# A change to a kernel

A Trainium2 kernel in raw Bass. Each change is traced through the code before it is run; then its result is given, and at the end why.

## The inputs

The reference program's inputs, by name, type and shape:

~~~text
L0_attn_input_: float32 [4, 512, 256]
L0_attn_in_proj_w: float32 [2112, 256]
L0_attn_conv1d_weight: float32 [1536, 1, 4]
L0_attn_conv1d_bias: float32 [1536]
L0_attn_z_bias: float32 [512]
L0_attn_D: float32 [64]
L0_attn_out_proj_w: float32 [256, 512]
L0_ffn_Wg1: float32 [8, 256]
L0_ffn_Wg2: float32 [8, 8]
L0_ffn_Wup: float32 [8, 128, 256]
L0_ffn_bup: float32 [8, 128]
L0_ffn_Wdown: float32 [8, 256, 128]
L0_ffn_bdown: float32 [8, 256]
L0_c: float32 [4, 256]
L0_wmod: float32 [256, 1536]
~~~

## The kernel

This version passes the check below. Parts that the changes do not touch are left out, as marked.

~~~python
from contextlib import ExitStack
import concourse.bass as bass
from concourse import mybir
P = 128
BATCH, SEQ, DM = 4, 512, 256
DI, N_HEAD, HEAD, N_GRP, D_STATE = 512, 64, 8, 8, 64
KSIZE = 4
CHUNK = 64
N_EXP, D_EXP = 8, 128
TOK = BATCH * SEQ
N_TILE = TOK // P
TPB = SEQ // P
KD = DM // P
CT_ = DI // P
N_PROJ = 4 * CT_
N_CONV = 3 * CT_
N_IN = 4 * DI + N_HEAD
EPS = 1e-5
RANGE = 60.0
TINY = 1e-30
LEVELS = 8
F32 = mybir.dt.float32
BF16 = mybir.dt.bfloat16
I32 = mybir.dt.int32
ALU = mybir.AluOpType
ACT = mybir.ActivationFunctionType
AX = mybir.AxisListType
C_ID, C_ONE, C_TRI, C_RANK = 0, P, 2 * P, 2 * P + CHUNK
C_ALL = C_RANK + N_EXP * N_EXP
E_MID, E_AB, E_BH, E_AL = 0, P, 2 * P, 3 * P
E_ALL = 4 * P
def program_order():
    steps = [("mod",)]
    steps += [("ln1", b) for b in range(BATCH)]
    steps += [("dt", 0), ("dt", 1)]
    steps += [("softplus",), ("factors", 0), ("factors", 1), ("decays",), ("flag",)]
    steps += [("proj", 0, m) for m in range(N_PROJ)]
    for slot in range(BATCH + 1):
        steps.append(("gates", slot))
        proj = [("proj", slot + 1, m) for m in range(N_PROJ)] if slot + 1 < BATCH else []
        ffn = []
        if slot:
            b = slot - 1
            ffn = [("hid", b), ("gate1", b), ("gate2", b), ("score", b), ("spread", b)]
            ffn += [("up", b, e) for e in range(N_EXP)]
            ffn += [("down", b, i) for i in range(TPB)]
        rest = len(ffn)
        if slot < BATCH:
            for i in range(TPB):
                for n, kind in enumerate(("tr", "state", "y", "z", "out")):
                    steps.append((kind, slot, i))
                    if n < 3 and proj:
                        steps.append(proj.pop(0))
                    if ffn and n < 4:
                        steps.append(ffn.pop(0))
                    if kind == "out":
                        steps.append(("norm", slot, i))
        steps += ffn
        steps += proj
    return steps
def bank_jobs(step, tail):
    kind = step[0]
    ffn = [7, 2, 0, 1, 5, 6] if tail else [7, 2]
    if kind == "mod":
        return {"mod": 7}
    if kind == "ln1":
        return {("hT", step[1], k): (0, 1, 2, 3)[2 * (step[1] % 2) + k] for k in range(KD)}
    if kind == "dt":
        return {("dt", step[1]): 5 + step[1]}
    if kind == "factors":
        return {("E", step[1]): step[1]}
    if kind == "decays":
        return {("D", n): (2, 3, 4, 5)[n] for n in range(4)}
    if kind == "flag":
        return {"flag": 7}
    if kind == "proj":
        return {step: step[2] % 2}
    if kind == "gates":
        return {step: 7}
    if kind == "tr":
        return {("xt",) + step[1:]: 2, ("bt",) + step[1:]: 2,
                ("cb", 0) + step[1:]: 3, ("cb", 1) + step[1:]: 4}
    if kind == "state":
        jobs = {("st", 0) + step[1:]: 3, ("st", 1) + step[1:]: 4}
        if step[2] == TPB - 1:
            del jobs[("st", 1) + step[1:]]
        return jobs
    if kind == "y":
        return {("y", 0) + step[1:]: 5, ("y", 1) + step[1:]: 6}
    if kind == "z":
        return {step: 2}
    if kind == "out":
        return {step: 7}
    if kind == "hid":
        return {("hid", step[1], 0): 7, ("hid", step[1], 1): 2}
    if kind in ("gate1", "gate2"):
        return {step: 7}
    if kind == "spread":
        return {("sT", step[1]): 7, ("s3", step[1]): 2}
    if kind == "up":
        e = step[2]
        return {step: ffn[2 * e % len(ffn)], ("bc",) + step[1:]: ffn[(2 * e + 1) % len(ffn)]}
    if kind == "down":
        return {step: ffn[(3 + step[2]) % len(ffn)]}
    return {}
def adaln_block(nc, x_d, cT_d, wmod_d, win_d, cw_d, cb_d, zb_d, dh_d, wo_d, wg1_d, wg2_d,
                wup_d, bup_d, wdn_d, bdn_d, const_d, early_d, sel_d, gen_d, out_d):
    STEPS = program_order()
    tail_from = max(n for n, s in enumerate(STEPS) if s[0] in ("out", "norm"))
    bank_of, use_no, used = {}, {}, [0] * 8
    for n, step in enumerate(STEPS):
        for job, bank in bank_jobs(step, n > tail_from).items():
            bank_of[job], use_no[job] = bank, used[bank]
            used[bank] += 1
    bank2_before = {}
    n2 = 0
    for n, step in enumerate(STEPS):
        n2 += sum(1 for b in bank_jobs(step, n > tail_from).values() if b == 2)
        if step[0] == "y":
            bank2_before[step[1:]] = n2
    with ExitStack() as ctx:
        def sb(name, shape, dt=F32):
            return ctx.enter_context(nc.sbuf_tensor(name, shape, dt))
        def sem(name):
            return ctx.enter_context(nc.semaphore(name))
        ps = ctx.enter_context(nc.psum_tensor("ps", [P, 8, 512], F32))
        cst = sb("cst", [P, C_ALL])
        win = sb("win", [P, KD, N_IN])
        cw = sb("cw", [P, N_CONV, KSIZE])
        cb = sb("cb", [P, N_CONV])
        zb = sb("zb", [P, CT_])
        dh = sb("dh", [P, N_HEAD])
        wog = sb("wog", [P, CT_, DM])
        wg1 = sb("wg1", [P, KD, N_EXP])
        wg2 = sb("wg2", [N_EXP, N_EXP])
        wup = sb("wup", [P, KD, N_EXP * D_EXP])
        bup = sb("bup", [P, N_EXP])
        wdg = sb("wdg", [P, N_EXP, DM])
        bdg = sb("bdg", [N_EXP, DM])
        sel = sb("sel", [3 * N_EXP, N_EXP, P], BF16)
        identb = sb("identb", [P, P], BF16)
        half = sb("half", [P, 1])
        csb = sb("csb", [P, KD, BATCH])
        csil = sb("csil", [P, KD, BATCH])
        modT = sb("modT", [P, 6 * KD, BATCH])
        gates = sb("gates", [P, 2, DM])
        gsg = sb("gsg", [P, 2, KD, BATCH])
        hT = sb("hT", [P, KD, TOK])
        x1 = sb("x1", [P, 2, TPB, DM])
        conv = sb("conv", [P, 2, N_CONV, SEQ])
        sz = sb("sz", [P, CT_, SEQ])
        dt = sb("dt", [P, N_TILE, N_HEAD])
        fu = sb("fu", [P, N_TILE, N_HEAD])
        fv = sb("fv", [P, N_TILE, N_HEAD])
        fq = sb("fq", [P, N_TILE, N_HEAD])
        dec = sb("dec", [P, N_TILE, 2, N_HEAD // 2])
        flg = sb("flg", [P, 2])
        flsum = sb("flsum", [P, 1])
        flag = sb("flag", [1, 1], I32)
        xtok = sb("xtok", [P, 2, DI])
        xv = sb("xv", [P, 2, DI])
        btok = sb("btok", [P, 2, DI])
        gm = sb("gm", [P, 2, 2, 4 * CHUNK])
        ytok = sb("ytok", [P, 2, DI])
        yT = sb("yT", [P, 2, CT_, P])
        st = sb("st", [P, 4, 4 * CHUNK])
        scr = sb("scr", [P, 2, KD * P])
        xn = sb("xn", [P, 4, DM])
        bns = sb("bns", [P, 2, 6])
        mv = sb("mv", [P, 2, 2])
        rst = sb("rst", [P, 2, 1])
        hs = sb("hs", [P, N_EXP, SEQ])
        lg = sb("lg", [P, TPB, N_EXP])
        top = sb("top", [P, TPB, N_EXP])
        cmp_ = sb("cmp", [P, TPB, N_EXP, N_EXP])
        eq = sb("eq", [P, TPB, N_EXP, N_EXP])
        rank = sb("rank", [P, TPB, N_EXP])
        msum = sb("msum", [P, TPB])
        dl = sb("dl", [P, TPB, N_EXP])
        tl = sb("tl", [P, TPB, N_EXP])
        sc = sb("sc", [P, TPB, N_EXP])
        s3 = sb("s3", [P, TPB, 3, N_EXP], BF16)
        sT = sb("sT", [N_EXP, SEQ])
        th = sT
        s3T = sb("s3T", [3 * N_EXP, SEQ], BF16)
        g_tab = sb("g_tab", [P, 3, P])
        g_fac = sb("g_fac", [P, 2, N_HEAD])
        g_xs = sb("g_xs", [P, DI])
        g_st = sb("g_st", [P, 4 * CHUNK])
        g_dec = sb("g_dec", [P, N_HEAD // 2])
        lent = conv[:, 1].rearrange("p m t -> p (m t)")
        xin = lent[:, 0:N_TILE * DM].rearrange("p (i d) -> p i d", i=N_TILE)
        half_cols = (N_TILE // 2) * N_HEAD
        base = N_TILE * DM
        sp_t, sp_l = (lent[:, base + 1024 * k:base + 1024 * (k + 1)] for k in range(2))
        sp_w = xtok[:, :, :].rearrange("p a c -> p (a c)")
        sp_m = ytok[:, :, :].rearrange("p a c -> p (a c)")
        early = yT[:, 0].rearrange("p m t -> p (m t)")
        sel32 = xv[0:3 * N_EXP, :, :].rearrange("p a c -> p (a c)")
        wmod = hs[:, :, :].rearrange("p e t -> p (e t)")[:, 0:KD * 6 * DM].rearrange("p (k n) -> p k n", k=KD)
        dt_f = dt[:, :, :].rearrange("p i h -> p (i h)")
        fu_f = fu[:, :, :].rearrange("p i h -> p (i h)")
        fv_f = fv[:, :, :].rearrange("p i h -> p (i h)")
        fq_f = fq[:, :, :].rearrange("p i h -> p (i h)")
        ident = cst[:, C_ID:C_ID + P]
        ld_x = [sem(f"ld_x{b}") for b in range(BATCH)]
        names = ["cst", "c", "wmod", "win", "small", "wup", "ffn"]
        ld = {n: sem("ld_" + n) for n in names}
        ld_wo = sem("ld_wo")
        ld_wd = sem("ld_wd")
        ld_bd = sem("ld_bd")
        ld_res = [sem(f"ld_res{k}") for k in range(2)]
        full = [sem(f"bank{k}_full") for k in range(8)]
        consts_made = sem("consts_made")
        consts_cast = sem("consts_cast")
        csil_ready = sem("csil_ready")
        mod_ready = sem("mod_ready")
        diag_ready = sem("diag_ready")
        gates_ready = sem("gates_ready")
        pool_chain = sem("pool_chain")
        dve_chain = sem("dve_chain")
        act_chain = sem("act_chain")
        var_ready = sem("var_ready")
        rstd_ready = sem("rstd_ready")
        xn_ready = sem("xn_ready")
        xn_used = sem("xn_used")
        hT_ready = sem("hT_ready")
        abs_ready = sem("abs_ready")
        relu_ready = sem("relu_ready")
        expt_ready = sem("expt_ready")
        onep_ready = sem("onep_ready")
        ln_ready = sem("ln_ready")
        dt_ready = sem("dt_ready")
        q_ready = sem("q_ready")
        eclip_ready = sem("eclip_ready")
        uv_ready = sem("uv_ready")
        dec_ready = sem("dec_ready")
        clip_counted = sem("clip_counted")
        flag_ready = sem("flag_ready")
        tap0 = sem("tap0_written")
        taps = sem("taps_added")
        silu_done = sem("silu_done")
        xtok_ready = sem("xtok_ready")
        btok_ready = sem("btok_ready")
        gm_ready = sem("gm_ready")
        xv_ready = sem("xv_ready")
        xq_ready = sem("xq_ready")
        st_ready = sem("st_ready")
        yo_done = sem("yo_done")
        lg_ready = sem("lg_ready")
        ytok_ready = sem("ytok_ready")
        yT_ready = sem("yT_ready")
        x1_ready = sem("x1_ready")
        wog_ready = sem("wog_ready")
        wdg_ready = sem("wdg_ready")
        hid_ready = sem("hid_ready")
        th_ready = sem("th_ready")
        dl_ready = sem("dl_ready")
        tl_ready = sem("tl_ready")
        sc_ready = sem("sc_ready")
        sT_ready = sem("sT_ready")
        h_ready = sem("h_ready")
        hs_ready = sem("hs_ready")
        x2_ready = sem("x2_ready")
        g_table = sem("general_table_loaded")
        g_pe = sem("general_tensor_steps")
        g_act = sem("general_scalar_steps")
        g_dve = sem("general_vector_steps")
        stored = [sem(f"stored{k}") for k in range(2)]
        def bank(job):
            return ps[:, bank_of[job], :]
        def wait_bank(eng, job):
            eng.wait_ge(full[bank_of[job]], use_no[job] + 1)
        def done(eng, kind, tiles):
            if tiles > 0:
                where = divmod(tiles - 1, TPB)
                wait_bank(eng, (kind, 1) + where if kind == "y" else (kind,) + where)
        def tile_no(b, i):
            return b * TPB + i
        def chunks_before(b, i):
            return b * (2 * TPB - 1) + 2 * i
        def releases():
            when = {"mod": (mod_ready, 1), "flag": (flag_ready, 1)}
            for b in range(BATCH):
                for k in range(KD):
                    when["hT", b, k] = (hT_ready, KD * b + k + 1)
                    when["hid", b, k] = (hid_ready, KD * b + k + 1)
                for m in range(N_PROJ):
                    when["proj", b, m] = ((taps, 3 * (N_CONV * b + m + 1)) if m < N_CONV
                                          else (silu_done, N_PROJ * b + m + 1))
                when["gate1", b] = (th_ready, b + 1)
                when["gate2", b] = (lg_ready, b + 1)
                when["sT", b] = (sT_ready, 2 * b + 1)
                when["s3", b] = (sT_ready, 2 * b + 2)
                for e in range(N_EXP):
                    when["up", b, e] = (h_ready, N_EXP * b + e + 1)
                    when["bc", b, e] = (hs_ready, N_EXP * b + e + 1)
                for i in range(TPB):
                    n = tile_no(b, i)
                    when["xt", b, i] = (xtok_ready, n + 1)
                    when["bt", b, i] = (btok_ready, n + 1)
                    when["z", b, i] = (yT_ready, n + 1)
                    when["out", b, i] = (x1_ready, n + 1)
                    when["down", b, i] = (x2_ready, n + 1)
                    for a in range(2):
                        when["cb", a, b, i] = (gm_ready, 2 * n + a + 1)
                        when["st", a, b, i] = (st_ready, chunks_before(b, i) + a + 1)
                        when["y", a, b, i] = (ytok_ready, 2 * n + a + 1)
            for b in range(BATCH + 1):
                when["gates", b] = (gates_ready, b + 1)
            for h in range(2):
                when["dt", h] = (relu_ready, h + 1)
                when["E", h] = (clip_counted, h + 1)
            for n in range(4):
                when["D", n] = (dec_ready, 2 * n + 2)
            return when
        when_read = releases()
        before = {}
        for job in bank_of:
            for other in bank_of:
                if bank_of[other] == bank_of[job] and use_no[other] == use_no[job] - 1:
                    before[job] = other
        def wait_bank_free(pe, job):
            if job in before:
                pe.wait_ge(*when_read[before[job]])
        G_PRE = {"pe": 1, "act": 0, "dve": 2}
        G_LEVEL = {"pe": 5, "act": 1, "dve": 7}
        G_FIRST = {"pe": 2, "act": 3, "dve": 2}
        G_OTHER = {"pe": 4, "act": 3, "dve": 7}
        def g_before(engine, n):
            rows, i = divmod(n, TPB)
            tiles_first = rows + (1 if i else 0)
            return (n * (G_PRE[engine] + LEVELS * G_LEVEL[engine]) + tiles_first * G_FIRST[engine]
                    + (n - tiles_first) * G_OTHER[engine])
        g_bank = ps[:, 2, :]
        def general_pe(pe, b, i):
            n = tile_no(b, i)
            p0, a0, d0 = (g_before(e, n) for e in ("pe", "act", "dve"))
            tok = slice(i * P, (i + 1) * P)
            pe.wait_ge(btok_ready, n + 1)
            for j in range(CT_):
                ins = pe.transpose(g_bank[:, j * P:(j + 1) * P], conv[:, b % 2, j, tok], ident)
            ins.then_inc(g_pe, 1)
            p, a, d = p0 + G_PRE["pe"], a0 + G_PRE["act"], d0 + G_PRE["dve"]
            with pe.Fori(0, LEVELS) as lv:
                pe.wait_ge(g_dve, d + lv * G_LEVEL["dve"])
                pe.wait_ge(g_table, 16 * ((LEVELS + 1) * n + 1) + 16 * lv)
                for w in range(2):
                    ins = pe.matmul(g_bank[:, w * N_HEAD:(w + 1) * N_HEAD], g_tab[:, w, :], dt[:, n, :],
                                    start=True, stop=True)
                ins.then_inc(g_pe, 1)
                pe.wait_ge(g_act, a + 1 + lv * G_LEVEL["act"])
                for par in range(2):
                    if par:
                        pe.wait_ge(g_dve, d + 4 + lv * G_LEVEL["dve"])
                    rows = slice(64 * par, 64 * par + 64)
                    for j in range(CT_):
                        ins = pe.matmul(g_bank[:, j * P:(j + 1) * P], conv[rows, b % 2, CT_ + j, tok],
                                        conv[rows, b % 2, 2 * CT_ + j, tok], start=True, stop=True)
                    ins.then_inc(g_pe, 1)
                    pe.wait_ge(g_dve, d + 2 + 3 * par + lv * G_LEVEL["dve"])
                    for j in range(CT_):
                        g = 2 * j + par
                        ins = pe.matmul(g_bank[:, j * 64:(j + 1) * 64], g_gm(n)[:, j * P:(j + 1) * P],
                                        g_xs[:, g * 64:(g + 1) * 64], start=True, stop=True)
                    ins.then_inc(g_pe, 1)
            p, a, d = (p + LEVELS * G_LEVEL["pe"], a + LEVELS * G_LEVEL["act"], d + LEVELS * G_LEVEL["dve"])
            pe.wait_ge(g_dve, d)
            pe.wait_ge(g_table, 16 * (LEVELS + 1) * (n + 1))
            for w in range(3):
                ins = pe.matmul(g_bank[:, w * N_HEAD:(w + 1) * N_HEAD], g_tab[:, w, :], dt[:, n, :],
                                start=True, stop=True)
            ins.then_inc(g_pe, 1)
            pe.wait_ge(g_act, a + 3)
            pe.wait_ge(g_dve, d + 1)
            if i:
                for par in range(2):
                    if par:
                        pe.wait_ge(g_dve, d + 3)
                    rows = slice(64 * par, 64 * par + 64)
                    for j in range(CT_):
                        ins = pe.matmul(g_bank[:, j * 64:(j + 1) * 64], conv[rows, b % 2, 2 * CT_ + j, tok],
                                        g_st[rows, j * 64:(j + 1) * 64], start=True, stop=True)
                    ins.then_inc(g_pe, 1)
                pe.wait_ge(g_dve, d + 5)
            for g in range(N_GRP):
                j, par = g // 2, g % 2
                ins = pe.matmul(ps[64 * par:64 * par + 64, 2, j * 64:(j + 1) * 64],
                                btok[:, n % 2, g * 64:(g + 1) * 64], g_xs[:, g * 64:(g + 1) * 64],
                                start=True, stop=True)
            ins.then_inc(g_pe, 1)
            pe.wait_ge(g_dve, g_before("dve", n + 1))
        def general_act(act, b, i):
            n = tile_no(b, i)
            p0, a0, d0 = (g_before(e, n) for e in ("pe", "act", "dve"))
            p, d = p0 + G_PRE["pe"], d0 + G_PRE["dve"]
            with act.Fori(0, LEVELS) as lv:
                act.wait_ge(g_dve, d + lv * G_LEVEL["dve"])
                act.dma_start(g_tab[:, :, :], g_src[bass.ds(lv, 1)].rearrange("o p w c -> (o p) w c")
                              ).then_inc(g_table, 16)
                act.wait_ge(g_pe, p + 1 + lv * G_LEVEL["pe"])
                act.activation(g_fac[:, :, :].rearrange("p w h -> p (w h)"), g_bank[:, 0:2 * N_HEAD], ACT.Exp,
                               scale=-1.0).then_inc(g_act, 1)
            p, d = p + LEVELS * G_LEVEL["pe"], d + LEVELS * G_LEVEL["dve"]
            act.wait_ge(g_dve, d)
            act.dma_start(g_tab[:, :, :], g_src[LEVELS]).then_inc(g_table, 16)
            act.wait_ge(g_pe, p + 1)
            act.activation(g_fac[:, :, :].rearrange("p w h -> p (w h)"), g_bank[:, 0:2 * N_HEAD], ACT.Exp,
                           scale=-1.0).then_inc(g_act, 1)
            for par in range(2):
                rows = slice(64 * par, 64 * par + 64)
                src = ps[rows, 2, 2 * N_HEAD:3 * N_HEAD].rearrange("p (j a h) -> p a j h", a=2, h=8)[:, par]
                act.activation(g_dec[rows, :].rearrange("p (j h) -> p j h", h=8), src, ACT.Exp,
                               scale=-1.0).then_inc(g_act, 1)
            act.wait_ge(g_dve, g_before("dve", n + 1))
        def general_dve(dve, b, i):
            n = tile_no(b, i)
            p0, a0, d0 = (g_before(e, n) for e in ("pe", "act", "dve"))
            xraw = xv[:, n % 2, :]
            y = ytok[:, n % 2, :]
            def scaled(w):
                return g_fac[:, w, :, None].to_broadcast([P, N_HEAD, HEAD])
            def add_y(par, count):
                yv = y.rearrange("p (j a h d) -> p a j h d", a=2, h=8, d=HEAD)[:, par]
                u = g_fac[:, 1, :].rearrange("p (j a h) -> p a j h", a=2, h=8)[:, par]
                part = scr[:, 0, :].rearrange("p (j h d) -> p j h d", h=8, d=HEAD)
                dve.tensor_tensor(part, g_bank[:, 0:256].rearrange("p (j h d) -> p j h d", h=8, d=HEAD),
                                  u[:, :, :, None].to_broadcast([P, CT_, 8, HEAD]), ALU.mult).then_inc(g_dve, 1)
                dve.wait_ge(g_dve, count + 1)
                y3 = y.rearrange("p (j a c) -> p a j c", a=2, c=64)[:, par]
                dve.tensor_tensor(y3, y3, scr[:, 0, :].rearrange("p (j c) -> p j c", c=64),
                                  ALU.add).then_inc(g_dve, 1)
            dve.wait_ge(ytok_ready, 2 * n + 2)
            dve.wait_ge(g_pe, p0 + 1)
            dve.tensor_copy(xraw, g_bank).then_inc(g_dve, 1)
            dve.memset(y, 0.0).then_inc(g_dve, 1)
            p, a, d = p0 + G_PRE["pe"], a0 + G_PRE["act"], d0 + G_PRE["dve"]
            dve.wait_ge(g_dve, d)
            with dve.Fori(0, LEVELS) as lv:
                ld_, lp = lv * G_LEVEL["dve"], lv * G_LEVEL["pe"]
                dve.wait_ge(g_dve, d + ld_)
                dve.wait_ge(g_act, a + 1 + lv * G_LEVEL["act"])
                dve.tensor_tensor(g_xs[:, :].rearrange("p (h d) -> p h d", d=HEAD),
                                  xraw.rearrange("p (h d) -> p h d", d=HEAD), scaled(0),
                                  ALU.mult).then_inc(g_dve, 1)
                for par in range(2):
                    dve.wait_ge(g_pe, p + 2 + 2 * par + lp)
                    dve.tensor_tensor(g_gm(n).rearrange("p (j s) -> p j s", s=P),
                                      g_bank.rearrange("p (j s) -> p j s", s=P),
                                      g_tab[:, 2:3, :].to_broadcast([P, CT_, P]), ALU.mult).then_inc(g_dve, 1)
                    dve.wait_ge(g_pe, p + 3 + 2 * par + lp)
                    add_y(par, d + 2 + 3 * par + ld_)
            p, a, d = (p + LEVELS * G_LEVEL["pe"], a + LEVELS * G_LEVEL["act"], d + LEVELS * G_LEVEL["dve"])
            dve.wait_ge(g_act, a + 3)
            dve.wait_ge(g_dve, d)
            dve.tensor_tensor(g_xs[:, :].rearrange("p (h d) -> p h d", d=HEAD),
                              xraw.rearrange("p (h d) -> p h d", d=HEAD), scaled(0), ALU.mult).then_inc(g_dve, 1)
            if i:
                for par in range(2):
                    dve.wait_ge(g_pe, p + 2 + par)
                    add_y(par, d + 1 + 2 * par)
                dve.wait_ge(g_pe, p + 4)
                s3v = g_st[:, :].rearrange("p (h d) -> p h d", d=HEAD)
                dve.tensor_tensor(s3v, s3v, g_dec[:, :, None].to_broadcast([P, N_HEAD // 2, HEAD]),
                                  ALU.mult).then_inc(g_dve, 1)
                dve.wait_ge(g_dve, d + 6)
                dve.tensor_tensor(g_st[:, :], g_st[:, :], g_bank[:, 0:256], ALU.add).then_inc(g_dve, 1)
            else:
                dve.wait_ge(g_pe, p + 2)
                dve.tensor_copy(g_st[:, :], g_bank[:, 0:256]).then_inc(g_dve, 1)
            dve.wait_ge(g_dve, g_before("dve", n + 1))
        def g_gm(n):
            return gm[:, n % 2].rearrange("p a c -> p (a c)")
        g_src = gen_d.rearrange("l p (w c) -> l p w c", w=3)
        block = ctx.enter_context(nc.Block())
        @block.sync
        def _(sp):
            xr = x_d.rearrange("b (i p) d -> b p i d", p=P)
            outr = out_d.rearrange("b (i p) d -> b p i d", p=P)
            sp.dma_start(xin[:, 0:TPB, :], xr[0]).then_inc(ld_x[0], 16)
            sp.dma_start(cst[:, :], const_d).then_inc(ld["cst"], 16)
            sp.dma_start(early, early_d).then_inc(ld["cst"], 16)
            sp.dma_start(sel32, sel_d).then_inc(ld["cst"], 16)
            sp.dma_start(csb[:, :, :], cT_d.rearrange("(k p) b -> p k b", p=P)).then_inc(ld["c"], 16)
            for b in range(1, BATCH):
                sp.dma_start(xin[:, b * TPB:(b + 1) * TPB, :], xr[b]).then_inc(ld_x[b], 16)
            wmod_r = wmod_d.rearrange("(k p) n -> p k n", p=P)
            sp.dma_start(wmod, wmod_r).then_inc(ld["wmod"], 16)
            sp.dma_start(win[:, :, :], win_d.rearrange("(k p) n -> p k n", p=P)).then_inc(ld["win"], 16)
            for t, d in ((cw[:, :, :], cw_d), (cb[:, :], cb_d), (zb[:, :], zb_d), (dh[:, :], dh_d)):
                sp.dma_start(t, d).then_inc(ld["small"], 16)
            for t, d in ((wg1[:, :, :], wg1_d.rearrange("(k p) e -> p k e", p=P)), (wg2[:, :], wg2_d),
                         (bup[:, :], bup_d)):
                sp.dma_start(t, d).then_inc(ld["ffn"], 16)
            sp.dma_start(wup[:, :, :], wup_d.rearrange("(k p) n -> p k n", p=P)).then_inc(ld["wup"], 16)
            wo_r = wo_d.rearrange("(j p) n -> p j n", p=P)
            wd_r = wdn_d.rearrange("e p n -> p e n")
            for b in range(BATCH + 1):
                if b < BATCH:
                    if b >= 1:
                        done(sp, "out", TPB * b)
                    sp.dma_start(wog[:, :, :], wo_r).then_inc(ld_wo, 16)
                    if b >= 2:
                        sp.wait_ge(stored[b % 2], 16 * TPB * (b // 2))
                    sp.dma_start(x1[:, b % 2], xr[b]).then_inc(ld_res[b % 2], 16)
                    if b >= 1:
                        done(sp, "down", TPB * b)
                    sp.dma_start(wdg[:, :, :], wd_r).then_inc(ld_wd, 16)
                    sp.dma_start(bdg[:, :], bdn_d).then_inc(ld_bd, 16)
                if b >= 1:
                    for i in range(TPB):
                        sp.wait_ge(x2_ready, tile_no(b - 1, i) + 1)
                        sp.dma_start(outr[b - 1][:, i, :], x1[:, (b - 1) % 2, i, :]).then_inc(
                            stored[(b - 1) % 2], 16)
            for k in range(2):
                sp.wait_ge(stored[k], 16 * TPB * (BATCH // 2))
        @block.gpsimd
        def _(pool):
            chain = [0]
            def link(ins):
                chain[0] += 1
                ins.then_inc(pool_chain, 1)
                pool.wait_ge(pool_chain, chain[0])
            def rstd(n):
                pool.wait_ge(var_ready, n + 1)
                link(pool.tensor_scalar(rst[:, n % 2], mv[:, n % 2, 1:2], EPS, None, ALU.add))
                pool.tensor_tensor(rst[:, n % 2], rst[:, n % 2], half[:, 0:1], ALU.pow).then_inc(rstd_ready, 1)
            pool.memset(half[:, :], -0.5).then_inc(consts_made, 1)
            pool.wait_ge(consts_made, 1)
            for step in STEPS:
                kind = step[0]
                if kind == "ln1":
                    for i in range(TPB):
                        rstd(tile_no(step[1], i))
                elif kind == "tr":
                    b, i = step[1:]
                    n = tile_no(b, i)
                    if i == 0:
                        pool.wait_ge(gates_ready, b + 1)
                        pool.wait_ge(ld_wo, 16 * (b + 1))
                        pool.tensor_tensor(wog[:, :, :], wog[:, :, :],
                                           gates[:, 0:1, :].to_broadcast([P, CT_, DM]),
                                           ALU.mult).then_inc(wog_ready, 1)
                    r = n % 2
                    pool.wait_ge(uv_ready, 4)
# ... lines 546 to 552 left out
                    pool.tensor_tensor(xv[:, r].rearrange("p (h d) -> p h d", d=HEAD), xh,
                                       fv[:, n, :, None].to_broadcast([P, N_HEAD, HEAD]),
                                       ALU.mult).then_inc(xv_ready, 1)
                    pool.wait_ge(xv_ready, n + 1)
                    pool.tensor_tensor(xh, xh, fq[:, n, :, None].to_broadcast([P, N_HEAD, HEAD]),
                                       ALU.mult).then_inc(xq_ready, 1)
                elif kind == "norm":
# ... lines 560 to 571 left out
        def _(act):
            pending = []
            def silu_conv():
                if not pending:
                    return
                b, m = pending.pop()
                act.wait_ge(taps, 3 * (N_CONV * b + m + 1))
                dst = conv[:, b % 2, m, :]
                act.activation(dst, dst, ACT.Silu).then_inc(silu_done, 1)
            out_of_range = [None]
            act.wait_ge(ld["c"], 16)
            act.activation(csil[:, :, :], csb[:, :, :], ACT.Silu).then_inc(csil_ready, 1)
            for step in STEPS:
                kind = step[0]
# ... lines 586 to 615 left out
                elif kind == "decays":
                    for n in range(4):
# ... lines 618 to 620 left out
                        for par in range(2):
                            rows = slice(64 * par, 64 * par + 64)
                            src = ps[rows, bank_of[("D", n)], 0:cnt * N_HEAD].rearrange(
                                "p (i j a h) -> p i j a h", j=CT_, a=2, h=8)[:, :, :, par, :]
                            dst = dec[rows, 8 * h:8 * h + cnt, which, :].rearrange("p i (j h) -> p i j h", h=8)
                            ins = act.activation(dst, src, ACT.Exp, scale=-1.0)
                            ins.then_inc(dec_ready, 1)
                elif kind == "proj":
# ... lines 629 to 647 left out
                    else:
                        silu_conv()
                        if m == N_CONV:
                            act.wait_ge(yT_ready, TPB * b)
                        act.activation(sz[:, m - N_CONV, :], bank(step), ACT.Silu,
                                       bias=zb[:, m - N_CONV:m - N_CONV + 1]).then_inc(silu_done, 1)
                elif kind == "gates":
# ... lines 655 to 662 left out
                elif kind == "tr":
# ... lines 664 to 672 left out
                    if n >= 2:
                        done(act, "y", n - 1)
                    act.activation(btok[:, n % 2, :], bank(("bt", b, i)), ACT.Copy).then_inc(btok_ready, 1)
                elif kind == "y":
                    with act.If(out_of_range[0] > 0):
# ... lines 678 to 703 left out
                elif kind == "up":
                    b, e = step[1:]
                    wait_bank(act, step)
                    if b >= 1 and e == 0:
                        done(act, "down", TPB * b)
                    act.activation(hs[:, e, :], bank(step), ACT.Silu, bias=bup[:, e:e + 1]).then_inc(h_ready, 1)
        @block.vector
        def _(dve):
            chain = [0]
            def link(ins):
                chain[0] += 1
                ins.then_inc(dve_chain, 1)
                dve.wait_ge(dve_chain, chain[0])
            def stats(src, n):
                if n >= 2:
                    dve.wait_ge(xn_ready, n - 1)
                link(dve.bn_stats(bns[:, n % 2, :], src))
                dve.bn_aggr(mv[:, n % 2, :], bns[:, n % 2, :]).then_inc(var_ready, 1)
            def normalize(src, n):
                dve.wait_ge(rstd_ready, n + 1)
                dve.wait_ge(var_ready, n + 1)
                if n >= 4:
                    group, i = divmod(n - 4, TPB)
                    if i < TPB - 1:
                        dve.wait_ge(xn_used, (TPB - 1) * group + i + 1)
                    else:
                        wait_bank(dve, ("hT", group, 1) if group < BATCH else ("hid", group - BATCH, 1))
                dve.tensor_scalar(xn[:, n % 4, :], src, mv[:, n % 2, 0:1], rst[:, n % 2, 0:1],
                                  ALU.subtract, ALU.mult).then_inc(xn_ready, 1)
            out_of_range = [None]
# ... lines 734 to 737 left out
            for step in STEPS:
# ... lines 739 to 786 left out
                elif kind == "factors":
# ... lines 788 to 790 left out
                    dve.wait_ge(dt_ready, 2)
                    dve.tensor_scalar(sp_l[:, s], bank(("E", h)), -RANGE, RANGE, ALU.max,
                                      ALU.min).then_inc(eclip_ready, 1)
                    dve.wait_ge(eclip_ready, h + 1)
# ... lines 795 to 807 left out
                elif kind == "flag":
# ... lines 809 to 814 left out
                    for h in range(2):
                        s = slice(512 * h, 512 * h + 512)
                        fq_h = fq[:, 8 * h:8 * h + 8, :]
                        link(dve.reciprocal(fq_f[:, s], dt_f[:, s]))
                        dve.tensor_tensor(fq_h, fq_h, dh[:, None, :].to_broadcast([P, 8, N_HEAD]),
                                          ALU.mult).then_inc(q_ready, 1)
                elif kind == "proj":
# ... lines 822 to 959 left out
        def _(pe):
            def tile_cols(i):
                return slice(i * P, (i + 1) * P)
# ... lines 963 to 978 left out
            for step in STEPS:
# ... lines 980 to 990 left out
                elif kind == "dt":
# ... lines 992 to 995 left out
                    for i in range(8):
                        n = 8 * h + i
                        pe.wait_ge(hT_ready, KD * (n // TPB + 1))
                        for k in range(KD):
                            ins = pe.matmul(bank(job)[:, i * N_HEAD:(i + 1) * N_HEAD], hT[:, k, tile_cols(n)],
                                            win[:, k, 4 * DI:N_IN], start=(k == 0), stop=(k == KD - 1))
                    ins.then_inc(full[bank_of[job]], 1)
# ... lines 1003 to 1009 left out
                elif kind == "decays":
                    pe.wait_ge(dt_ready, 2)
                    for n in range(4):
# ... lines 1013 to 1018 left out
                        else:
                            pe.matmul(bank(job)[:, 0:cnt], early[:, E_BH:E_BH + P], dt_f[:, lo:lo + cnt],
                                      start=True, stop=False)
                            ins = pe.matmul(bank(job)[:, 0:cnt], early[:, E_AL:E_AL + P],
                                            dt_f[:, lo + N_HEAD:lo + N_HEAD + cnt], start=False, stop=True)
                        ins.then_inc(full[bank_of[job]], 1)
                elif kind == "flag":
# ... lines 1026 to 1051 left out
                elif kind == "tr":
                    b, i = step[1:]
                    pe.wait_ge(silu_done, N_PROJ * b + N_CONV)
                    for job, base in ((("xt", b, i), 0), (("bt", b, i), CT_)):
# ... lines 1056 to 1059 left out
                        if base == 0:
                            for par in range(2):
                                rows = slice(64 * par, 64 * par + 64)
                                job = ("cb", par, b, i)
                                wait_bank_free(pe, job)
                                for j in range(CT_):
                                    for c in range(2):
                                        t = slice(i * P + c * CHUNK, i * P + (c + 1) * CHUNK)
                                        ins = pe.matmul(
                                            ps[64 * c:64 * c + 64, bank_of[job], j * CHUNK:(j + 1) * CHUNK],
                                            conv[rows, b % 2, CT_ + j, t], conv[rows, b % 2, 2 * CT_ + j, t],
                                            start=True, stop=True)
                                ins.then_inc(full[bank_of[job]], 1)
                elif kind == "state":
                    b, i = step[1:]
                    n = tile_no(b, i)
                    pe.wait_ge(btok_ready, n + 1)
                    pe.wait_ge(xv_ready, n + 1)
                    for c in range(2):
                        job = ("st", c, b, i)
                        if job not in bank_of:
                            continue
                        rows = slice(64 * c, 64 * c + 64)
                        wait_bank_free(pe, job)
                        for g in range(N_GRP):
                            j, par = g // 2, g % 2
                            ins = pe.matmul(ps[64 * par:64 * par + 64, bank_of[job], j * CHUNK:(j + 1) * CHUNK],
                                            btok[rows, n % 2, g * 64:(g + 1) * 64],
                                            xv[rows, n % 2, g * 64:(g + 1) * 64], start=True, stop=True)
                        ins.then_inc(full[bank_of[job]], 1)
                elif kind == "y":
# ... lines 1091 to 1096 left out
                    for par in range(2):
                        rows = slice(64 * par, 64 * par + 64)
                        for c in range(2):
                            if i == 0 and c == 0:
# ... lines 1101 to 1103 left out
                            for j in range(CT_):
                                ins = pe.matmul(
                                    ps[64 * c:64 * c + 64, bank_of[("y", par, b, i)], j * CHUNK:(j + 1) * CHUNK],
                                    conv[rows, b % 2, 2 * CT_ + j, t], st[rows, k % 4, j * CHUNK:(j + 1) * CHUNK],
                                    start=(j == 0), stop=False, skip_group_check=True)
                    ins.then_inc(yo_done, 1)
                    pe.wait_ge(yo_done, n + 1)
                    for par in range(2):
                        job = ("y", par, b, i)
                        for c in range(2):
                            rows = slice(64 * c, 64 * c + 64)
                            for j in range(CT_):
                                g = 2 * j + par
                                last = pe.matmul(
                                    ps[rows, bank_of[job], j * CHUNK:(j + 1) * CHUNK],
                                    gm[rows, n % 2, par, j * CHUNK:(j + 1) * CHUNK],
                                    xv[rows, n % 2, g * 64:(g + 1) * 64],
                                    start=(i == 0 and c == 0 and j == 0), stop=True, skip_group_check=True)
                        if par == 0:
# ... lines 1123 to 1206 left out
def _shape_constants():
# ... lines 1208 to 1215 left out
    early[:, E_MID:E_MID + P] = same * (((tt >= mid) & (kk >= mid) & (kk <= tt)) * 1.0
                                    - ((tt < mid) & (kk < mid) & (kk > tt)) * 1.0)
    rows = np.arange(P)[:, None] * np.ones((1, P))
    early[:, E_AB:E_AB + P] = (rows >= mid) & (rows < CHUNK + mid)
    early[:, E_BH:E_BH + P] = rows >= CHUNK + mid
    early[:, E_AL:E_AL + P] = rows < mid
    c[:, C_TRI:C_TRI + CHUNK] = (k % CHUNK) <= np.arange(CHUNK)[None, :]
    s = np.zeros((P, N_EXP, P), np.float32)
# ... lines 1224 to 1248 left out
def kernel(**inputs):
    import numpy as np
    import concourse.bacc as bacc
    from concourse.bass_utils import run_bass_kernel_spmd
    a = {k: np.asarray(v) for k, v in inputs.items()}
    cont = np.ascontiguousarray
    def by_tile(v):
        return cont(np.moveaxis(v.reshape((-1, P) + v.shape[1:]), 0, 1))
    arrays = {
# ... lines 1258 to 1263 left out
        "b_z": by_tile(a["L0_attn_z_bias"]),
        "d_head": cont(np.broadcast_to(a["L0_attn_D"], (P, N_HEAD))),
        "w_out_T": cont(a["L0_attn_out_proj_w"].T),
        "w_g1_T": cont(a["L0_ffn_Wg1"].T),
# ... lines 1268 to 1278 left out
    args = [nc.dram_tensor(n, v.shape, mybir.dt.from_np(v.dtype), kind="ExternalInput").ap()
            for n, v in arrays.items()]
    args.append(nc.dram_tensor("out", (BATCH, SEQ, DM), F32, kind="ExternalOutput").ap())
    adaln_block(nc, *args)
# ... lines 1283 to 1285 left out
~~~

## The check

Each version is built for the chip and then run in the instruction-level simulator with its race detector on. The run must end, and the outputs must be finite and agree with the reference within bounds. A version can fail by a data race, a semaphore race, a deadlock, NaN or inf, wrong values, a read of memory that it has not written, or a refusal by the build. The simulator fills memory that was never written with NaN and refuses most reads of bytes that still belong to an earlier tile. The race detector takes semaphore waits and drains, with what follows from them, as order. Queue order serves between TensorE's matmuls and transposes, except in the row-tile case below; on another engine it does not order a compute instruction's write after an earlier compute instruction's read, whatever the distance. It also counts as data races, when nothing orders them, two engines on one PSUM bank and 32-partition quadrant, reads included; two matmuls from different row tiles of one tiling mode into one bank and quadrant; and two Pool instructions in which different Q7 cores both read or both write the same 16 partitions, the cores being counted from each operand's start partition. A wait on an engine's compute instruction covers its earlier compute instructions. Most reads of SBUF or PSUM bytes last written under another tensor's name are refused, padding included.

## Change 1, to the kernel above

~~~diff
--- before.py
+++ after.py
@@ -16,8 +16,9 @@
 N_CONV = 3 * CT_
 N_IN = 4 * DI + N_HEAD
 EPS = 1e-5
-RANGE = 60.0
+RANGE = 0.5
 TINY = 1e-30
+G_BANK = 2
 LEVELS = 8
 F32 = mybir.dt.float32
 BF16 = mybir.dt.bfloat16
@@ -112,12 +113,13 @@
         for job, bank in bank_jobs(step, n > tail_from).items():
             bank_of[job], use_no[job] = bank, used[bank]
             used[bank] += 1
-    bank2_before = {}
-    n2 = 0
+    g_after = {}
     for n, step in enumerate(STEPS):
-        n2 += sum(1 for b in bank_jobs(step, n > tail_from).values() if b == 2)
+        for job, bank in bank_jobs(step, n > tail_from).items():
+            if bank == G_BANK:
+                last_job = job
         if step[0] == "y":
-            bank2_before[step[1:]] = n2
+            g_after[step[1:]] = last_job
     with ExitStack() as ctx:
         def sb(name, shape, dt=F32):
             return ctx.enter_context(nc.sbuf_tensor(name, shape, dt))
@@ -332,12 +334,12 @@
             tiles_first = rows + (1 if i else 0)
             return (n * (G_PRE[engine] + LEVELS * G_LEVEL[engine]) + tiles_first * G_FIRST[engine]
                     + (n - tiles_first) * G_OTHER[engine])
-        g_bank = ps[:, 2, :]
+        g_bank = ps[:, G_BANK, :]
         def general_pe(pe, b, i):
             n = tile_no(b, i)
             p0, a0, d0 = (g_before(e, n) for e in ("pe", "act", "dve"))
             tok = slice(i * P, (i + 1) * P)
-            pe.wait_ge(btok_ready, n + 1)
+            pe.wait_ge(*when_read[g_after[b, i]])
             for j in range(CT_):
                 ins = pe.transpose(g_bank[:, j * P:(j + 1) * P], conv[:, b % 2, j, tok], ident)
             ins.then_inc(g_pe, 1)
@@ -385,7 +387,7 @@
                 pe.wait_ge(g_dve, d + 5)
             for g in range(N_GRP):
                 j, par = g // 2, g % 2
-                ins = pe.matmul(ps[64 * par:64 * par + 64, 2, j * 64:(j + 1) * 64],
+                ins = pe.matmul(ps[64 * par:64 * par + 64, G_BANK, j * 64:(j + 1) * 64],
                                 btok[:, n % 2, g * 64:(g + 1) * 64], g_xs[:, g * 64:(g + 1) * 64],
                                 start=True, stop=True)
             ins.then_inc(g_pe, 1)
@@ -409,9 +411,10 @@
                            scale=-1.0).then_inc(g_act, 1)
             for par in range(2):
                 rows = slice(64 * par, 64 * par + 64)
-                src = ps[rows, 2, 2 * N_HEAD:3 * N_HEAD].rearrange("p (j a h) -> p a j h", a=2, h=8)[:, par]
+                src = ps[rows, G_BANK, 2 * N_HEAD:3 * N_HEAD].rearrange("p (j a h) -> p a j h", a=2, h=8)[:, par]
                 act.activation(g_dec[rows, :].rearrange("p (j h) -> p j h", h=8), src, ACT.Exp,
                                scale=-1.0).then_inc(g_act, 1)
+            act.preload_act_table(ACT.Silu)
             act.wait_ge(g_dve, g_before("dve", n + 1))
         def general_dve(dve, b, i):
             n = tile_no(b, i)
~~~

### Trace

1. Hunks in order.
 - `RANGE` goes from 60.0 to 0.5. It feeds the clip of `("E", h)` in "factors", and through the count of clipped entries the flag.
 - `G_BANK = 2` is a new constant.
 - `bank2_before` gives way to `g_after`, which maps (b, i) to the last job in bank 2 up to step "y".
 - `g_bank` and two `ps[..., 2, ...]` uses take `G_BANK`, the same number.
 - `general_pe` waits on `when_read[g_after[b, i]]` instead of `btok_ready`.
 - `general_act` gains `act.preload_act_table(ACT.Silu)` before its last wait.

2. What does RANGE = 0.5 do? `tensor_scalar(..., -RANGE, RANGE, ALU.max, ALU.min)` clips sums of dt inside a chunk of 64 to ±0.5. Sums over about 32 softplus values will usually exceed 0.5, so the flag should be nonzero and `act.If(out_of_range[0] > 0)` is taken. The fast path then uses factors near exp(±0.5), which are finite. The general path clears `y` with `dve.memset(y, 0.0)` and keeps its own `g_st`, so clipped values do not survive in the sum over states. The code that was idle now has to be right.

3. Which job does `g_after` name? For slot 0, i = 0 the steps are tr, proj, state, proj, y. Bank 2 gets ("xt",0,0), then ("bt",0,0), and the value is ("bt",0,0), giving `(btok_ready, 1)`. For slot 1, i = 0 "tr" is followed by hid, and ("hid",0,1) sits in bank 2, giving `(hid_ready, 2)`. For later tiles s3, bc or a "down" job can be last. The old wait on `btok_ready` would not have covered the reader of those; the new one does.

4. Can the new wait hang? The named job comes from a step before or at "y". A "y" step has banks 5 and 6 only. The producer matmul is earlier on the PE queue, and its reader belongs to an earlier step. `releases()` has entries for xt, bt, hid, s3, bc, down and z, so there is no missing key. No printed line delays these readers beyond "y".

5. Does one release cover all earlier users? Each job in bank 2 passes `wait_bank_free`, which waits for the reader of the previous job. The chain makes the last release sufficient. `btok` is read by the last general matmuls, and "state" already made PE wait `btok_ready, n + 1`.

6. Do the counts fit? DVE before the loop: copy and memset, 2. Per level: `g_xs` 1, then twice mask 1 and `add_y` 2, total 7. PE per level: factors 1, then two per parity, 5. ACT: 1. After the loop for i = 0: PE 1 + 1 = 2, DVE 1 + 1 = 2, ACT 3. For i > 0: PE 1 + 2 + 1 = 4, DVE 1 + 4 + 2 = 7. All match the tables. `g_before("dve", 1)` = 58 + 2 = 60, and `g_before("dve", 16)` = 928 + 8 + 84 = 1020. `g_table` reaches 16·9·16 = 2304, with thresholds 16(9n+1)+16lv.

7. First trip, n = 0, lv = 0. PE transposes and g_pe = 1. DVE copies and clears, g_dve = 2. ACT waits for 2, loads `g_tab`, and PE waits for 16 and writes factors, g_pe = 2. ACT waits for p + 1 = 2 and writes `g_fac`, g_act = 1. DVE then writes `g_xs`, g_dve = 3. PE writes the products after g_act 1, g_pe = 3, and DVE waits for p + 2 = 3 and masks, g_dve = 4. PE waits for d + 2 = 4. DVE waits for g_pe 4 and runs `add_y`, g_dve 5 and 6. Parity 1 starts on PE after d + 4 = 6. The level ends at g_dve 9 = d + 7, and the next level starts there. A middle trip, lv = 4, starts at 30, and the last, lv = 7, ends at 58.

8. Do same-engine writes follow their reads by a wait? `scr[:, 0]` is read by the add and overwritten by the next parity; PE waited for that add, and DVE waits for PE. `g_gm` is rewritten after PE's later increment. `g_tab` is reloaded only after g_dve of the whole level, which follows PE's reads. `g_fac` is rewritten behind the same wait. These are ordered.

9. Bank 2 with two engines? The Trainium skill's PSUM page makes any two engines on one bank and quadrant a collision. ACT reads factors before PE's next write, by `pe.wait_ge(g_act, ...)`. DVE reads only after PE's matching increment. In the final part PE waits for a + 3, which covers all three exponentials. Row tiles 0–63 and 64–127 both write the bank, but `if par: pe.wait_ge(g_dve, ...)` separates them. PE's last wait on `g_before("dve", n + 1)` protects the following z.

10. Buffers shared with the fast path: DVE overwrites `xv[n % 2]` after `ytok_ready, 2n+2`, so PE's fast reads are done. Pool's next write of that slot belongs to tile n + 2; its waits are partly left out, but the token values it reads come after that tile's `xtok_ready`, which appears to be ACT's and then follows the general path.

11. Are values complete? `g_xs` is `xraw` times exp of minus a table product. No printed line multiplies by dt, while the fast path builds D/dt by `reciprocal(fq_f, dt_f)`, which hints that its tokens carry dt. Where the skip term joins the values of `ytok` is in left-out lines. The tables in `_general_tables` are left out too. This stays an open risk, not a finding.

12. Layout: B is `CT_ + j`, C is `2 * CT_ + j`, so the product is key by query, and used as stationary it gives query rows. The state uses 64·par rows with `g_dec[rows]` in the same j, h order. The start=True matmuls are single ones in disjoint columns or partitions, so cleared bits lose nothing. No fault appears.

13. The new preload follows the Exp calls. The ScalarE page says a function missing from the active set gives a wrong result, but also that this is normally prevented by a load before every activation that needs one, so right values after the branch do not rest on this preload. It writes no tensor. `bank2_before` has no printed reader; one in a left-out line would be a name error, which cannot be seen.

14. Weighing: the counts and orders close on all three engines. The riskiest new access is PE's transposes into bank 2 after FFN jobs, closed by `pe.wait_ge(*when_read[g_after[b, i]])`. The main doubt is numeric, the dt factor in a path that now runs, with wrong values as the likeliest alternative. The forecast is a narrow pass.

Verdict before the run: it passes the check (chance of passing: 56 in 100).

### Result

The version passed the check.

## Why change 1 passed

A near version failed with a data race:

~~~text
PsumBankConflict: PSUM bank conflict (core 0): PE WRITE(ps) and the earlier DVE READ(ps) both use PSUM bank 2, partitions 0-31, and nothing orders them: the earlier instruction is DVE instruction #581 and engine PE is only synchronized with DVE instructions through #575.
Prior Instruction I-2435 : DVE TensorTensor wait:S[h_ready]>=1 out=[dt.float32@hs_set:[[4096, 128], [1, 512]]] in=[dt.float32@hs_set:[[4096, 128], [1, 512]], dt.float32@ps_set+1024:[[4096, 128], [1, 512]]] op=AluOpType.mult  update:S[hs_ready]++1
[cut]
~~~

From that version to this one (the hunks that bear on the fault; 3 others are left out):

~~~diff
--- before.py
+++ after.py
@@ -113,10 +114,11 @@
             bank_of[job], use_no[job] = bank, used[bank]
             used[bank] += 1
-    bank2_before = {}
-    n2 = 0
+    g_after = {}
     for n, step in enumerate(STEPS):
-        n2 += sum(1 for b in bank_jobs(step, n > tail_from).values() if b == 2)
+        for job, bank in bank_jobs(step, n > tail_from).items():
+            if bank == G_BANK:
+                last_job = job
         if step[0] == "y":
-            bank2_before[step[1:]] = n2
+            g_after[step[1:]] = last_job
     with ExitStack() as ctx:
         def sb(name, shape, dt=F32):
@@ -333,10 +335,10 @@
             return (n * (G_PRE[engine] + LEVELS * G_LEVEL[engine]) + tiles_first * G_FIRST[engine]
                     + (n - tiles_first) * G_OTHER[engine])
-        g_bank = ps[:, 2, :]
+        g_bank = ps[:, G_BANK, :]
         def general_pe(pe, b, i):
             n = tile_no(b, i)
             p0, a0, d0 = (g_before(e, n) for e in ("pe", "act", "dve"))
             tok = slice(i * P, (i + 1) * P)
-            pe.wait_ge(btok_ready, n + 1)
+            pe.wait_ge(*when_read[g_after[b, i]])
             for j in range(CT_):
                 ins = pe.transpose(g_bank[:, j * P:(j + 1) * P], conv[:, b % 2, j, tok], ident)
~~~

The place most likely to break is PE's first write into bank 2 on the general path, the `pe.transpose(g_bank...)` calls. Before tile (1, 1), `program_order` puts `("spread", 0)` after "tr" and `("up", 0, 0)` after "state". `bank_jobs` gives `("bc", 0, 0)` the bank `ffn[1]` = 2.

Its reader is the DVE multiply in the message: it waits `h_ready>=1`, reads `ps_set+1024` (2 × 512, bank 2) and increments `hs_ready`. The near version waited only `btok_ready, n + 1`, here 6, an ACT increment that says nothing of that read. PE was synchronized with DVE through #575, and the read is #581. The PE instruction is not named; the transposes of tile (1, 1) are the likely writer.

Now `g_after[1, 1]` is `("bc", 0, 0)`, and `pe.wait_ge(*when_read[g_after[b, i]])` waits for `(hs_ready, 1)`, exactly that read's increment.

The deciding rule, from the message, the check and the Trainium skill's PSUM page alike, is that two engines on one bank and quadrant need an order. The old wait also stands in the kernel before the change. There RANGE was 60.0 and the general branch was likely not taken (not run separately).

On a chip. No chip run of this version is shown, and a pass in the simulator leaves that open.

The trace in hindsight. Step 3 decided it: the old wait "would not have covered the reader of those; the new one does". Its list has one false entry: "s3, bc or a "down" job can be last". s3 is never last, because `up` 0 follows it before the next "y". For b ≥ 1 the last jobs are hid, bc 0, bc 4 and down 0; for b = 0 always bt. The counts in steps 6 and 7 recount correctly. Step 5 rests partly on left-out `wait_bank_free` calls, step 10 on an unseen xtok writer. The pass settles, in the simulator, step 11's doubt on dt and step 13's on a left-out reader of `bank2_before`.

To carry over. When a rarely taken branch borrows a PSUM bank inside an interleaved schedule, find the last job in that bank before each entry and check that the entry wait, or what the engine has already waited for, covers that job's read, not only some earlier user's.
